# A change to a kernel

A Trainium2 kernel in raw Bass. Each change is traced through the code before it is run; then its result is given, and at the end why.

## The inputs

From the reference program:

~~~python
kernel_name = 'mk_decoder_preln_d4_seqx_r4_55d34e'
~~~

The reference program's inputs, by name, type and shape:

~~~text
x: float32 [8, 100, 256]
ctx_1024: float32 [8, 361, 256]
ctxb_2048x8: float32 [8, 361, 8]
mask_Bx1x1xS2_if1: int32 [8, 1, 1, 361]
mask_BxSxS2_bk0: bool [8, 100, 361]
L0_attn_w_q: float32 [16, 64, 256]
L0_attn_w_k: float32 [16, 64, 256]
L0_attn_w_v: float32 [16, 64, 256]
L0_attn_w_o: float32 [1024, 256]
L0_xattn_Wq: float32 [256, 256]
L0_xattn_bq: float32 [256]
L0_xattn_Wk: float32 [256, 256]
L0_xattn_bk: float32 [256]
L0_xattn_Wv: float32 [256, 256]
L0_xattn_bv: float32 [256]
L0_xattn_Wo: float32 [256, 256]
L0_xattn_bo: float32 [256]
L0_ffn_Ws1: float32 [256, 128]
L0_ffn_Ws2: float32 [128, 256]
L0_ffn_W1: float32 [8, 256, 128]
L0_ffn_W2: float32 [8, 128, 256]
L0_ffn_Wr: float32 [256, 8]
L1_attn_Wq: float32 [256, 256]
L1_attn_bq: float32 [256]
L1_attn_Wk: float32 [256, 256]
L1_attn_bk: float32 [256]
L1_attn_Wv: float32 [256, 256]
L1_attn_bv: float32 [256]
L1_attn_Wo: float32 [256, 256]
L1_attn_bo: float32 [256]
L1_xattn_Wq: float32 [256, 256]
L1_xattn_bq: float32 [256]
L1_xattn_Wk: float32 [256, 256]
L1_xattn_bk: float32 [256]
L1_xattn_Wv: float32 [256, 256]
L1_xattn_bv: float32 [256]
L1_xattn_Wo: float32 [256, 256]
L1_xattn_bo: float32 [256]
L1_ffn_gate_w: float32 [256, 8]
L1_ffn_gate_b: float32 [8]
L1_ffn_w1: float32 [8, 256, 1024]
L1_ffn_b1: float32 [8, 1024]
L1_ffn_w2: float32 [8, 1024, 256]
L1_ffn_b2: float32 [8, 256]
L1_ffn_ws1: float32 [256, 1024]
L1_ffn_bs1: float32 [1024]
L1_ffn_ws2: float32 [1024, 256]
L1_ffn_bs2: float32 [256]
L2_attn_delta: float32 [256, 2, 1]
L2_attn_alpha: float32 [256, 2, 1]
L2_attn_beta: float32 [256, 2, 1]
L2_attn_gamma: float32 [256, 2]
L2_attn_omega: float32 [256]
L2_xattn_Wq: float32 [256, 256]
L2_xattn_Wkv: float32 [512, 256]
L2_xattn_Wout: float32 [256, 256]
L2_ffn_Wr: float32 [8, 256]
L2_ffn_W1: float32 [8, 256, 1024]
L2_ffn_W2: float32 [8, 1024, 256]
L3_attn_q_c: float32 [64, 256]
L3_attn_beta: float32 [16]
L3_attn_Wq: float32 [256, 256]
L3_attn_bq: float32 [256]
L3_attn_Wk: float32 [256, 256]
L3_attn_bk: float32 [256]
L3_attn_Wv: float32 [256, 256]
L3_attn_bv: float32 [256]
L3_attn_Wo: float32 [256, 256]
L3_attn_bo: float32 [256]
L3_xattn_Wq: float32 [256, 256]
L3_xattn_Wk: float32 [256, 256]
L3_xattn_Wv: float32 [256, 256]
L3_xattn_Wo: float32 [256, 256]
L3_xattn_bo: float32 [256]
L3_ffn_Wg: float32 [256, 256]
L3_ffn_bg: float32 [256]
L3_ffn_We: float32 [8, 256, 256]
L3_ffn_be: float32 [8, 256]
~~~

## The kernel

This version passes the check below. Parts that the changes do not touch are left out, as marked.

~~~python
from contextlib import ExitStack
import numpy as np
import concourse.bass as bass
from concourse import mybir
B, S, E = 8, 100, 256
P = 128
KC = E // P
SKV = 361
CH = 121
NCH = 3
PADKV = CH * NCH
LAST = SKV - CH * (NCH - 1)
# ... lines 13 to 23 left out
class Net:
    def __init__(self, nc, ctx, dram):
        self.nc, self.ctx, self.dram = nc, ctx, dram
        self.x = ctx.enter_context(nc.sbuf_tensor("x", [S, B, E], F32))
        self.ident = ctx.enter_context(nc.sbuf_tensor("ident", [P, P], F32))
# ... lines 29 to 32 left out
        self.wide = ctx.enter_context(nc.psum_tensor("wide", [P, 4, 512], F32))
# ... lines 34 to 37 left out
    def sem(self, name):
        self.sems.append(self.nc.alloc_semaphore(name=name))
# ... lines 40 to 49 left out
def load_weights(sp, net, pairs, loaded):
    for tile, source in pairs:
        sp.dma_start(tile, source).then_inc(loaded, 16)
    return 16 * len(pairs)
# ... lines 54 to 79 left out
class Context:
# ... lines 81 to 84 left out
    def load(self, sp, net, which=(0, 1, 2)):
# ... lines 86 to 88 left out
    def wait(self, engine, b):
        for (b0, _), loaded in zip(self.parts, self.loaded):
            if b0 == b:
                engine.wait_ge(loaded, 16)
# ... lines 93 to 96 left out
class Ahead:
# ... lines 98 to 100 left out
        self.net = net
# ... lines 102 to 107 left out
    def bank(self, u):
# ... lines 109 to 111 left out
    def project(self, pe, what, u):
        kind, b, i = what
        bank, ctxt = self.bank(u), self.net.context.tile
        if kind == "k":
            for k in range(KC):
                last = pe.matmul(bank[:, 0:SKV], self.wk[:, k, i * P:(i + 1) * P], ctxt[:, b, k, :], start=k == 0, stop=k == KC - 1)
            return last
        for c in range(*self.V_PARTS[i]):
            at = (c - self.V_PARTS[i][0]) * E
            rows = self.rows_of(c)
            for k in range(KC):
                last = pe.matmul(bank[0:rows, at:at + E], ctxt[:, b, k, c * CH:c * CH + rows], self.wv[:, k, :], start=k == 0, stop=k == KC - 1)
        return last
    def copy(self, act, what, u):
        kind, b, i = what
        bank = self.bank(u)
# ... lines 128 to 132 left out
class Given:
    def __init__(self, net, ctx, name):
        self.kd = ctx.enter_context(net.nc.sbuf_tensor(name + "_kd", [P, B, KC, PADKV], F32))
        self.v1 = ctx.enter_context(net.nc.sbuf_tensor(name + "_v1", [CH, B, NCH, 16 * 17 + 32 - 17], F32))
# ... lines 137 to 145 left out
def l0_attn(net):
    nc, dram = net.nc, net.dram
    H, D = 16, 64
    HD = H * D
    MC = HD // P
    PAIRS = B // 2
    OCTETS = 2 * B
    PS = 2 * S
    J = MC // 2
    HALF = HD // 2
    order = [("xt", 0, 0)]
    order += [(w, 0, i) for w in "qk" for i in (0, 1)]
    early, late = {}, {}
    for o in range(OCTETS):
        pair, at = divmod(o, 4)
# ... lines 161 to 178 left out
    unit = {what: u for u, what in enumerate(order)}
    RING = 3
    with ExitStack() as ctx:
        def sb(name, shape, dt=F32):
            return ctx.enter_context(nc.sbuf_tensor("l0a_" + name, shape, dt))
# ... lines 184 to 188 left out
        qt, kt = sb("qt", [P, 2, MC, PS]), sb("kt", [P, 2, MC, PS])
# ... lines 190 to 194 left out
        pt = sb("pt", [S, 2, 2, J, S])
        yt = sb("yt", [P, 2, MC, S])
        sem = {n: net.sem("l0a_" + n) for n in (
            "x0_loaded", "x1_loaded", "ident_loaded", "qk0_loaded", "qk1_loaded", "causal_loaded", "wv_loaded", "wo_loaded",
            "var_ready", "std_ready", "xn_ready", "unit_psum", "unit0_free", "unit1_free", "unit2_free",
            "s_psum", "s_taken", "s_ready", "e_ready", "p_ready", "pt_psum", "pt_ready", "y_psum", "y_ready")}
        unit_free = [sem[f"unit{i}_free"] for i in range(RING)]
# ... lines 202 to 204 left out
            engine.wait_ge(sem["unit_psum"], unit[what] + 1)
        def wait_read(engine, what):
            engine.wait_ge(unit_free[unit[what] % RING], unit[what] // RING + 1)
        with nc.Block() as block:
# ... lines 209 to 211 left out
                sp.dma_start(net.ident[:], dram["ident"]).then_inc(sem["ident_loaded"], 16)
# ... lines 213 to 222 left out
            def _(pe):
                def project(what):
# ... lines 225 to 232 left out
                        pe.wait_ge(sem["xn_ready"], n + 1)
# ... lines 234 to 260 left out
                    last.then_inc(sem["unit_psum"], 1)
                def score(o):
# ... lines 263 to 269 left out
                    cols = slice(b % 2 * S, (b % 2 + 1) * S)
# ... lines 271 to 371 left out
                pool.wait_ge(sem["xn_ready"], 1)
                pool.memset(net.tiles.kt[:], -1.0)
            @block.vector
            def _(dve):
                def shift(o):
# ... lines 377 to 395 left out
                    last.then_inc(sem["xn_ready"], 1)
# ... lines 397 to 432 left out
def cross_attn16(net, name, rope=False, biases=False, key_mask=False, gate=False, fresh=False):
    nc, dram = net.nc, net.dram
    H, D, V, Q = 16, 16, 32, 4
    W = D + 1
    NQ = H // Q
    QUADS = B * NQ
    SCALE = D ** -0.5
    R = 32
    MASKED = -2.0 ** 100
    TURN = (2, 3, 0, 1)
# ... lines 443 to 449 stand in the diff
    with ExitStack() as ctx:
        def sb(n, shape, dt=F32):
            return ctx.enter_context(nc.sbuf_tensor(name + "_" + n, shape, dt))
        wk, wv, wq, wo = (None if fresh and n in ("wk", "wv") else sb(n, [P, KC, E]) for n in ("wk", "wv", "wq", "wo"))
        kd = net.given.kd if fresh else sb("kd", [P, B, KC, PADKV])
        both = sb("both", [P, 2 * B * KC * S])
        xt = both[:, 0:B * KC * S].rearrange("p (k b s) -> p k b s", k=KC, b=B)
        qt = both[:, B * KC * S:2 * B * KC * S].rearrange("p (b k s) -> p b k s", k=KC, b=B)
        sums = both[:].rearrange("p (b g s) -> p b g s", b=B, g=NQ)
        if biases:
            bq, bk = sb("bq", [P, KC]), sb("bk", [P, KC])
            bv = sb("bv", [P, KC] if rope else [P, E])
        if gate:
# ... lines 463 to 469 stand in the diff
            maskrow = sb("maskrow", [B, KC, PADKV])
            dram_mask = nc.dram_tensor(name + "_mask", (B, KC, PADKV), F32).ap()
# ... lines 472 to 480 stand in the diff
        mx = sb("mx", [S, 2, P])
# ... lines 482 to 484 left out
        delta = sb("delta", [S, 2, E])
# ... lines 486 to 492 stand in the diff
            "back_psum", "y_ready", "yt_psum", "yt_ready", "out_psum", "out_done")}
        unit_free = [sem[f"unit{i}_free"] for i in range(4)]
# ... lines 495 to 500 left out
        wide = net.wide
        scored = (net.turned[:, 0, :], net.turned[:, 1, :], net.summed[:, 0, :], net.summed[:, 1, :])
# ... lines 503 to 519 stand in the diff
        UNITS = len(order)
        def freed(bank):
# ... lines 522 to 529 stand in the diff
            return v_bank[c // 2][0:rows_of(c), b % 2, (c % 2) * E:(c % 2 + 1) * E].rearrange("s (h d) -> s h d", h=H)
        with nc.Block() as block:
            @block.sync
            def _(sp):
# ... lines 534 to 540 stand in the diff
                    load_weights(sp, net, [(wv[:], dram[name + "_wv"])] + ([(bv[:], dram[name + "_bv"] if rope else dram[name + "_bv"].partition_broadcast(P))] if biases else []),
                                 sem["wv_loaded"])
                if key_mask:
                    load_weights(sp, net, [(maskrow[:].bitcast(I32), dram["key_mask"]), (valid[:].bitcast(I32), dram["key_words"].rearrange("p b c -> p (b c)"))], sem["words_loaded"])
                load_weights(sp, net, [(wq[:], dram[name + "_wq"])] + ([(bq[:], dram[name + "_bq"])] if biases else []), sem["wq_loaded"])
                if not fresh:
                    load_weights(sp, net, [(q4[W::R], dram["mask_on" if key_mask else "mask_off"])], sem["row_loaded"])
                load_weights(sp, net, [(wo[:], dram[name + "_wo"])] + ([(bo[:], dram[name + "_bo"].partition_broadcast(S))] if bo is not None else []), sem["wo_loaded"])
                if key_mask:
# ... lines 550 to 552 left out
                    for jj in range(2):
                        sp.dma_start(kt[W::R, jj], dram_mask.partition_broadcast(Q)).then_inc(sem["mask_spread"], 16)
                def spread_queries(half):
                    if fresh and half == 0:
                        sp.wait_ge(sem["q4_clear"], 1)
                    sp.wait_ge(sem["q_ready"], KC * (half + 1))
                    for j in range(0, P // D, 1 if fresh else 2):
                        to = R * (j % Q) + 1
                        sp.dma_start(q4[to:to + D, j // Q, half * HALF:(half + 1) * HALF], qt[j * D:(j + 1) * D, half * HALF:(half + 1) * HALF]).then_inc(q_spread[half], 16)
                def spread_keys(group):
                    b0, b1 = GROUPS[group]
                    if fresh:
                        sp.wait_ge(sem["kt_clear"], b1 // 2)
                    else:
                        sp.wait_ge(sem["kt_clear"], 1)
                        sp.wait_ge(sem["k_ready"], KC * b1)
                    for j in range(0, P // D, 1 if fresh else 2):
                        to = R * (j % Q) + 1
                        sp.dma_start(kt[to:to + D, j // Q, b0:b1], kd[j * D:(j + 1) * D, b0:b1]).then_inc(kt_spread[group], 16)
# ... lines 572 to 577 left out
            def _(pe):
                keep_busy(pe, net, 18 if fresh else 12)
                def project(what):
                    u = unit[what]
                    kind, b, m = what
                    bank = wide[:, u % 4, :]
                    if u >= 4:
                        pe.wait_ge(unit_free[u % 4], u // 4)
                    if kind == "k":
                        for k in range(KC):
                            last = pe.matmul(bank[:, 0:SKV], wk[:, k, m * P:(m + 1) * P], ctxt[:, b, k, :], start=k == 0, stop=k == KC - 1)
                    elif kind == "some":
                        pe.wait_ge(sem["valid_ready"], 1)
                        last = pe.matmul(bank[:, 0:B * NCH], ones[:], valid[:], start=True, stop=True)
                    elif kind == "x":
                        pe.wait_ge(sem["xn_ready"], 2 * b + 2)
# ... lines 594 to 610 stand in the diff
                        pe.wait_ge(v_free, b - 1)
                    for c in range(NCH):
                        bank = v_bank[c // 2][0:rows_of(c), b % 2, (c % 2) * E:(c % 2 + 1) * E]
                        for k in range(KC):
                            last = pe.matmul(bank, ctxt[:, b, k, c * CH:c * CH + rows_of(c)], wv[:, k, :], start=k == 0, stop=k == KC - 1)
# ... lines 616 to 673 left out
                def project_y(b):
# ... lines 675 to 680 left out
                        last = pe.matmul(net.turned[0:S, b % 2, 0:E], yt[:, b % 2, k, :], wo[:, k, :], start=k == 0, stop=k == KC - 1)
# ... lines 682 to 700 stand in the diff
                                project(("some", 0, 0))
                            for a in range(HALF):
# ... lines 703 to 711 stand in the diff
                            for m in range(KC):
                                project(("q", t - 2, m))
                if fresh:
                    for a in range(HALF):
                        project(("x", a, 0))
# ... lines 717 to 722 left out
                for bank in range(4):
                    pe.wait_ge(unit_free[bank], freed(bank))
# ... lines 725 to 757 left out
            def _(act):
                norm_stats_scalar(act, net, sem["var_ready"], sem["std_ready"])
                act.preload_act_table(ACT.Exp)
# ... lines 761 to 769 stand in the diff
                    act.drain().then_inc(sem["k_ready"], 1)
                def turned_x(a):
                    u = unit["x", a, 0]
                    act.wait_ge(sem["unit_psum"], u + 1)
                    act.activation(xt[:, :, 2 * a:2 * a + 2, :], wide[:, u % 4, 0:2 * KC * S].rearrange("p (k c s) -> p k c s", k=KC, c=2),
                                   ACT.Copy).then_inc(unit_free[u % 4], 1)
                    act.drain().then_inc(sem["xt_ready"], 1)
                def values(b):
                    act.wait_ge(sem["v_psum"], b + 1)
                    for c in range(NCH):
                        last = act.activation(values_of(b, c), values_psum(b, c), ACT.Copy)
                    last.then_inc(sem["v_ready"], 1)
                def gated(b):
                    act.wait_ge(sem["v_taken"], b + 1)
# ... lines 784 to 795 stand in the diff
                    if t == 1:
                        if rope:
# ... lines 798 to 810 left out
                def exps(n, turns):
                    for j in turns:
# ... lines 813 to 816 left out
                        act.activation(pt[:, h % 8], scored[j][0:CH, 0:NCH * S].rearrange("s (c t) -> s c t", c=NCH), ACT.Exp).then_inc(sem["p_ready"], 1)
# ... lines 818 to 827 left out
                def take(n):
                    act.wait_ge(sem["w_psum"], n + 1)
                    act.activation(sums[:, n // NQ, n % NQ, :], scored[0][:, LOW:LOW + S], ACT.Copy).then_inc(sem["sums_ready"], 1)
                if rope:
                    values(B - 1)
                if gate:
                    gated(B - 1)
                for n in range(QUADS + 2):
                    if n < QUADS:
# ... lines 837 to 844 left out
            def _(pool):
# ... lines 846 to 860 left out
                if fresh:
                    pool.wait_ge(sem["xn_ready"], B)
                    pool.memset(q4[:], 0.0)
                    pool.drain().then_inc(sem["q4_clear"], 1)
# ... lines 865 to 870 stand in the diff
                        to = R * (j % Q) + 1
                        pool.dma_start(q4[to:to + D, j // Q, half * HALF:(half + 1) * HALF], qt[j * D:(j + 1) * D, half * HALF:(half + 1) * HALF]).then_inc(q_pool[half], 16)
                def spread_keys(group):
                    b0, b1 = GROUPS[group]
                    pool.wait_ge(sem["k_ready"], KC * b1)
# ... lines 876 to 882 stand in the diff
                    spread_queries(1)
# ... lines 884 to 899 stand in the diff
                for b in range(B):
                    dve.bn_aggr(net.moments[:, b, :], net.stats[:, b, :])
                dve.drain()
# ... lines 903 to 911 stand in the diff
                for b in range(B):
                    normalise(dve, net, xn[:, b, :], b).then_inc(sem["xn_ready"], 1)
# ... lines 914 to 929 left out
                def values(b):
                    dve.wait_ge(sem["v_psum"], b + 1)
                    for c in range(NCH):
# ... lines 933 to 937 left out
                def queries(half, m):
# ... lines 939 to 972 stand in the diff
                    if not rope and not fresh and 2 <= t < B - 1:
                        values(t)
                    if key_mask and t == 1:
                        u = unit["some", 0, 0]
# ... lines 977 to 994 stand in the diff
                                      wide[0:S, 2 * pair:2 * pair + 2, 0:SKV], X_AX, ALU.max).then_inc(sem["m_ready"], 1)
                def with_maxima(n):
                    b, g = n // NQ, n % NQ
                    dve.wait_ge(sem["mt_psum"], n + 1)
                    if n + 1 < QUADS:
                        dve.wait_ge(sem["s_psum"], Q * (n + 2))
# ... lines 1001 to 1004 left out
                def got(b):
# ... lines 1006 to 1009 left out
                def divide(b):
                    if b >= 2:
                        dve.wait_ge(sem["yt_psum"], b - 1)
                    dve.tensor_tensor(y[:, b % 2], got(b)[:, :, 0:D], rs[:, b % 2].unsqueeze(2).broadcast_to([S, H, D]), ALU.mult).then_inc(sem["y_ready"], 1)
# ... lines 1014 to 1044 left out
def l2_cross(net):
    nc, dram = net.nc, net.dram
    D = 64
    SCALE = D ** -0.5
    HALF = B // 2
    COLS = HALF * S
    STEPS = KC * B
    kt, v = net.ahead.kt, net.ahead.v
    order = [("x", a, 0) for a in range(HALF)] + [("q", half, m) for half in range(2) for m in range(KC)]
    unit = {what: u for u, what in enumerate(order)}
    RING = 4
    def rows_of(c):
        return CH if c < NCH - 1 else LAST
    with ExitStack() as ctx:
        def sb(n, shape, dt=F32):
            return ctx.enter_context(nc.sbuf_tensor("l2x_" + n, shape, dt))
# ... lines 1061 to 1064 left out
        xt, qt = sb("xt", [P, KC, B, S]), sb("qt", [P, KC, B, S])
# ... lines 1066 to 1069 left out
        pt = sb("pt", [CH, 2, 2, NCH, S])
        yt = sb("yt", [P, 2, KC, S])
        sem = {n: net.sem("l2x_" + n) for n in (
            "wq_loaded", "wo_loaded", "words_loaded", "var_ready", "std_ready", "cleared", "xn_ready",
            "unit_psum", "unit0_free", "unit1_free", "unit2_free", "unit3_free", "s_psum", "m_ready", "e_ready", "p_ready", "t_psum", "pt_ready",
            "y_psum", "yt_ready", "out_psum", "out_done")}
        unit_free = [sem[f"unit{i}_free"] for i in range(RING)]
# ... lines 1077 to 1086 left out
        with nc.Block() as block:
# ... lines 1088 to 1093 left out
            def _(pe):
                keep_busy(pe, net, 12)
                def project(what):
                    kind, b, i = what
                    u = unit[what]
                    out = ring[u % RING]
                    if u >= RING:
                        pe.wait_ge(unit_free[u % RING], u // RING)
                    if kind == "x":
                        pe.wait_ge(sem["xn_ready"], 2 * b + 2)
                        for c in range(2):
                            for k in range(KC):
                                last = pe.transpose(out[:, (2 * k + c) * S:(2 * k + c + 1) * S], xn[:, 2 * b + c, k * P:(k + 1) * P], net.ident[0:S, 0:S])
                    else:
                        wait_read(pe, ("x", 2 * b + 1, 0))
                        for k in range(KC):
                            last = pe.matmul(out[:, 0:COLS], wq[:, k, i * P:(i + 1) * P],
                                             xt[:, k, b * HALF:(b + 1) * HALF, :].rearrange("p b s -> p (b s)"), start=k == 0, stop=k == KC - 1)
                    last.then_inc(sem["unit_psum"], 1)
# ... lines 1113 to 1171 left out
                    act.wait_ge(sem["unit_psum"], u + 1)
# ... lines 1173 to 1176 left out
                    act.wait_ge(sem["unit_psum"], u + 1)
# ... lines 1178 to 1216 left out
                    normalise(dve, net, xn[:, b, :], b).then_inc(sem["xn_ready"], 1)
                def copy_q(half, m):
                    u = unit["q", half, m]
                    dve.wait_ge(sem["unit_psum"], u + 1)
# ... lines 1221 to 1255 left out
def top_two_vector(dve, net, t, gap_ready, exp_ready, both=None, both_ready=None):
# ... lines 1257 to 1281 left out
        self.which = sb("which", [S, B, 8], U32)
# ... lines 1283 to 1290 left out
def l0_ffn(net):
    nc, dram = net.nc, net.dram
# ... lines 1293 to 1295 left out
    HALF = B * S // 2
    with ExitStack() as ctx:
        def sb(n, shape, dt=F32):
            return ctx.enter_context(nc.sbuf_tensor("l0f_" + n, shape, dt))
# ... lines 1300 to 1313 left out
        sem = {n: net.sem("l0f_" + n) for n in (
            "loaded", "w0", "w1", "w2", "var_ready", "std_ready", "xn_ready", "xt_psum", "xt_ready", "l_psum",
            "gap_ready", "exp_ready", "h_psum", "h_ready", "y_psum", "y_added")}
        wide, turned, summed = net.wide, net.turned, net.summed
# ... lines 1318 to 1336 left out
                    pe.wait_ge(sem["xn_ready"], b + 1)
                    if b >= 2:
                        pe.wait_ge(sem["xt_ready"], b - 1)
# ... lines 1340 to 1344 left out
                    pe.wait_ge(sem["xt_ready"], b + 1)
# ... lines 1346 to 1375 left out
                                   ACT.Copy).then_inc(sem["xt_ready"], 1)
# ... lines 1377 to 1394 left out
                    normalise(dve, net, xn[:, b % 2, :], b).then_inc(sem["xn_ready"], 1)
# ... lines 1396 to 1422 left out
def l1_attn(net):
    nc, dram = net.nc, net.dram
    H, D, V, Q, R = 16, 16, 32, 4, 32
    NQ = H // Q
    HALF = B // 2
    with ExitStack() as ctx:
        def sb(n, shape, dt=F32):
            return ctx.enter_context(nc.sbuf_tensor("l1a_" + n, shape, dt))
# ... lines 1431 to 1441 left out
        unit = sb("unit", [S, 2 * E])
# ... lines 1443 to 1446 left out
        shift = sb("shift", [S, 1])
# ... lines 1448 to 1454 left out
        sem = {n: net.sem("l1a_" + n) for n in (
            "loaded", "var_ready", "std_ready", "xn_ready", "xt_psum", "xt_ready", "qkv_psum", "qkv_ready", "sq_ready", "sum_ready",
            "root_ready", "qk_ready", "qkt_psum", "qkt_ready", "qm_ready", "cos_psum", "den_ready", "wt_ready", "w_psum", "sums_ready",
            "back_psum", "y_ready", "yt_psum", "yt_ready", "out_psum", "out_done")}
        wide, turned, summed = net.wide, net.turned, net.summed
        def bank_and_place(h):
            return (h % 8) // 2, 2 * (h // 8) + h % 2
        with nc.Block() as block:
# ... lines 1463 to 1466 left out
            def _(pe):
                keep_busy(pe, net, 18)
                def turn_x(b, slot, first):
                    pe.wait_ge(sem["xn_ready"], b + 1)
                    if not first:
                        pe.wait_ge(sem["xt_ready"], b - 1)
# ... lines 1473 to 1478 left out
                    pe.wait_ge(sem["xt_ready"], b + 1)
# ... lines 1480 to 1529 left out
                def project(b):
                    pe.wait_ge(sem["yt_ready"], b + 1)
                    for k in range(KC):
                        last = pe.matmul(summed[0:S, 1, E:2 * E], yt[:, b % 2, k, :], wo[:, k, :], start=k == 0, stop=k == KC - 1)
                    last.then_inc(sem["out_psum"], 1)
# ... lines 1535 to 1555 left out
            def _(act):
# ... lines 1557 to 1560 left out
                                   turned[:, slot, 0:KC * S].rearrange("p (k s) -> p k s", k=KC), ACT.Copy).then_inc(sem["xt_ready"], 1)
# ... lines 1562 to 1570 left out
                def scores(b, pair):
                    banks = slice(2 * pair, 2 * pair + 2)
                    got = wide[0:S, banks, 0:NQ * S]
# ... lines 1574 to 1624 left out
                    normalise(dve, net, xn[:, slot, :], b).then_inc(sem["xn_ready"], 1)
# ... lines 1626 to 1702 left out
    nc, dram = net.nc, net.dram
# ... lines 1704 to 1720 left out
        def sb(n, shape, dt=F32):
            return ctx.enter_context(nc.sbuf_tensor("l1f_" + n, shape, dt))
# ... lines 1723 to 1725 left out
        before, ones = sb("before", [S, S]), sb("ones", [S, P])
# ... lines 1727 to 1732 left out
        zeros = sb("zeros", [P, E])
# ... lines 1734 to 1755 left out
        sem = {n: net.sem("l1f_" + n) for n in (
            "loaded", "shared_loaded", "w0", "w1", "w2", "r0", "r1", "r2", "zeros_ready", "cleared", "var_ready", "std_ready", "xn_ready",
            "xt_psum", "xt_ready", "l_psum", "gap_ready", "exp_ready", "both_ready", "count_psum", "tiles_ready", "place_ready",
            "scattered", "sh_psum", "sh_ready", "sy_psum", "sy_added", "rt_psum", "rt_ready", "h_psum", "h_ready",
            "y_psum", "y_ready", "stored0", "stored1", "wk_loaded", "wv_loaded", "unit_psum", "unit0_free", "unit1_free", "unit2_free", "unit3_free")}
        unit_free = [sem[f"unit{i}_free"] for i in range(4)]
        gathered = [net.sem(f"l1f_gathered{i}") for i in range(TOP * B)]
        wide, turned, summed = net.wide, net.turned, net.summed
# ... lines 1764 to 1817 left out
                    pe.wait_ge(sem["xt_ready"], b + 1)
# ... lines 1819 to 1822 left out
                    pe.wait_ge(sem["xn_ready"], b + 1)
                    if b >= 2:
                        pe.wait_ge(sem["xt_ready"], b - 1)
# ... lines 1826 to 1883 left out
                def project(u):
                    if u >= 4:
                        pe.wait_ge(unit_free[u % 4], u // 4)
                    ahead.project(pe, units[u], u).then_inc(sem["unit_psum"], 1)
# ... lines 1888 to 2044 left out
        def sb(n, shape, dt=F32):
            return ctx.enter_context(nc.sbuf_tensor("l2a_" + n, shape, dt))
# ... lines 2047 to 2071 left out
                def project(u):
                    if u >= 4:
                        pe.wait_ge(unit_free[u % 4], u // 4)
                    ahead.project(pe, units[u], u).then_inc(sem["unit_psum"], 1)
# ... lines 2076 to 2171 left out
        def sb(n, shape, dt=F32):
            return ctx.enter_context(nc.sbuf_tensor("l2f_" + n, shape, dt))
# ... lines 2174 to 2253 left out
                def project(what):
                    kind, b, i = what
                    u = unit[what]
                    bank = wide[:, u % RING, :]
                    if u >= RING:
                        pe.wait_ge(unit_free[u % RING], u // RING)
                    if kind == "k":
                        if i == 0:
                            net.context.wait(pe, b)
                        for k in range(KC):
                            last = pe.matmul(bank[:, 0:SKV], wk[:, k, i * P:(i + 1) * P], net.context.tile[:, b, k, :], start=k == 0, stop=k == KC - 1)
                    else:
                        for c in range(*V_PARTS[i]):
                            at = (c - V_PARTS[i][0]) * E
                            for k in range(KC):
                                last = pe.matmul(bank[0:rows_of(c), at:at + E], net.context.tile[:, b, k, c * CH:c * CH + rows_of(c)], wv[:, k, :],
                                                 start=k == 0, stop=k == KC - 1)
                    last.then_inc(sem["unit_psum"], 1)
# ... lines 2272 to 2436 left out
def l3_attn(net):
# ... lines 2438 to 2457 left out
    with ExitStack() as ctx:
        def sb(n, shape, dt=F32):
            return ctx.enter_context(nc.sbuf_tensor("l3a_" + n, shape, dt))
# ... lines 2461 to 2465 left out
        bq, qs, sel = sb("bq", [P, 2, KC]), sb("qs", [P, 2, KC]), sb("sel", [P, 2])
# ... lines 2467 to 2474 left out
        kt, qt = sb("kt", [P, KC, TOKENS]), sb("qt", [P, KC, 2, TOKENS])
# ... lines 2476 to 2496 left out
        def copy_x(engine, what):
            u = unit[what]
            out = xt[:].rearrange("p k (s t) -> p k t s", t=T)[:, :, 2 * what[1]:2 * what[1] + 2, :]
            got = ring[u % RING][:, 0:2 * KC * S].rearrange("p (k c s) -> p k c s", k=KC, c=2)
# ... lines 2501 to 2505 left out
        with nc.Block() as block:
# ... lines 2507 to 2517 left out
            def _(pe):
                keep_busy(pe, net, 18)
                def project(what):
                    kind, n, i = what
                    u = unit[what]
                    out = ring[u % RING]
                    if u >= RING:
                        pe.wait_ge(unit_free[u % RING], u // RING)
                    if kind == "x":
                        pe.wait_ge(sem["xn_ready"], 2 * n + 2)
                        for k in range(KC):
                            for c in range(2):
                                last = pe.transpose(out[:, (2 * k + c) * S:(2 * k + c + 1) * S], xn[:, 2 * n + c, k * P:(k + 1) * P], net.ident[0:S, 0:S])
                    elif kind in "kq":
                        w = wk if kind == "k" else wq
                        t0, t1 = HALVES[n]
                        for k in range(KC):
                            last = pe.matmul(out[:, 0:t1 - t0], w[:, k, i * P:(i + 1) * P], xt[:, k, t0:t1], start=k == 0, stop=k == KC - 1)
                    elif kind == "a":
                        wait_read(pe, ("k", n, i // G))
                        rows = slice(R * (i % G), R * (i % G + 1))
                        t0, t1 = HALVES[n]
                        last = pe.matmul(out[:, 0:t1 - t0], qc[rows, i // G, :], kt[rows, i // G, t0:t1], start=True, stop=True)
                    elif kind == "v":
                        for k in range(KC):
                            last = pe.matmul(out[0:rows_of(n), 0:E], xt[:, k, tokens_of(n)], wv[:, k, :], start=k == 0, stop=k == KC - 1)
                    elif kind == "c":
                        for j in range(4 * i, 4 * i + 4):
                            pe.wait_ge(sem["cw_ready"], shifts["a", int(n >= 3), j] + 1)
                            last = pe.transpose(out[0:rows_of(n), j % 4 * P:(j % 4 + 1) * P], cwt[:, j, tokens_of(n)], net.ident[:])
                    last.then_inc(sem["unit_psum"], 1)
# ... lines 2549 to 2773 left out
            def _(dve):
# ... lines 2775 to 2784 left out
                def shift(n, j):
# ... lines 2786 to 2853 left out
def l3_ffn(net):
    nc, dram = net.nc, net.dram
    BANKS = NE * E // 512
    with ExitStack() as ctx:
        def sb(n, shape, dt=F32):
            return ctx.enter_context(nc.sbuf_tensor("l3f_" + n, shape, dt))
# ... lines 2860 to 2982 left out
def more_layouts(a, d, wide, col):
# ... lines 2984 to 3011 left out
    H, D, C = 16, 16, 64
# ... lines 3013 to 3024 left out
    at = np.arange(P)
# ... lines 3026 to 3059 left out
def _layouts(a):
# ... lines 3061 to 3088 left out
    words[:, 0:SKV] = a["mask_Bx1x1xS2_if1"].reshape(B, SKV)
    d["key_mask"] = np.stack([words] * KC, axis=1)
    d["key_words"] = words.reshape(B, NCH, CH).transpose(2, 0, 1)
    bits = np.zeros((B, S, -(-SKV // 4) * 4), np.bool_)
    bits[:, :, 0:SKV] = a["mask_BxSxS2_bk0"]
    d["query_mask"] = bits.view(np.int32)
    D = 16
# ... lines 3096 to 3107 stand in the diff
    return {k: np.ascontiguousarray(v) for k, v in d.items()}
# ... lines 3109 to 3118 left out
~~~

## The check

Each version is built for the chip and then run in the instruction-level simulator with its race detector on. The run must end, and the outputs must be finite and agree with the reference within bounds. A version can fail by a data race, a semaphore race, a deadlock, NaN or inf, wrong values, a read of memory that it has not written, or a refusal by the build. The simulator fills memory that was never written with NaN and refuses most reads of bytes that still belong to an earlier tile.

## Change 1, to the kernel above

~~~diff
--- before.py
+++ after.py
@@ -443,7 +443,6 @@
     LOW = 400
     HALF = B // 2
     COLS = HALF * S
-    CELLS = 6
     GROUPS = ((0, 2), (2, 4), (4, B))
     ctxt = None if fresh else net.context.tile
     kt, q4 = net.tiles.kt, net.tiles.q4
@@ -463,7 +462,6 @@
             energy = sb("energy", [CH, B * NCH, 8])
             gates = sb("gates", [CH, B * NCH])
         if rope:
-            swap = sb("swap", [P, P])
             cos, sin = sb("cos", [P, SKV]), sb("sin", [P, SKV])
         bo = sb("bo", [S, E]) if name + "_bo" in dram else None
         if key_mask:
@@ -472,9 +470,9 @@
             valid = sb("valid", [CH, B * NCH])
             ones, some = sb("ones", [CH, P]), sb("some", [P, B])
         xn = sb("xn", [S, B, E])
-        pt = sb("pt", [P, 2 * CELLS * COLS] if rope else [P, 2 * Q * NCH * S])
+        pt = sb("pt", [P, 3 * 2 * KC * COLS] if rope else [P, 2 * Q * NCH * S])
         if rope:
-            with_cos, with_sin = (pt[:, i * CELLS * COLS:(i + 1) * CELLS * COLS].rearrange("p (u s) -> p u s", u=CELLS) for i in range(2))
+            with_cos, with_sin, moved = (pt[:, i * 2 * KC * COLS:(i + 1) * 2 * KC * COLS].rearrange("p (u m s) -> p u m s", u=2, m=KC) for i in range(3))
         pt = pt[0:CH, 0:2 * Q * NCH * S].rearrange("p (h c s) -> p h c s", h=2 * Q, c=NCH)
         q2 = sb("q2", [P, 2, S])
         v1 = net.given.v1 if fresh else sb("v1", [CH, B, NCH, H * W + V - W])
@@ -486,7 +484,7 @@
         sem = {n: net.sem(name + "_" + n) for n in (
             "wk_loaded", "wv_loaded", "wq_loaded", "wo_loaded", "rope_loaded", "energy_loaded", "words_loaded", "row_loaded",
             "var_ready", "std_ready", "gate_sum", "gate_exp", "gate_ready", "ones_ready", "q4_clear", "kt_clear", "mask_ready", "mask_stored", "valid_ready",
-            "unit_psum", "unit0_free", "unit1_free", "unit2_free", "unit3_free", "xn_ready", "xt_ready", "rope_ready",
+            "unit_psum", "unit0_free", "unit1_free", "unit2_free", "unit3_free", "xn_ready", "xt_ready", "some_ready", "moved", "rotated",
             "v_psum", "v_taken", "v_ready", "k_ready", "q_ready", "kt0_spread", "kt1_spread", "kt2_spread", "q0_spread", "q1_spread",
             "kt0_pool", "kt1_pool", "kt2_pool", "q0_pool", "q1_pool", "mask_spread",
             "s_psum", "m_ready", "mt_psum", "q2_ready", "t_even", "t_odd", "p_ready", "w_psum", "sums_ready",
@@ -503,17 +501,13 @@
         v_bank = (net.turned, net.summed)
         SPREAD = 16 * (P // D) // (1 if fresh else 2)
         order = []
-        for t in range(B + 1):
-            if t < B and not fresh:
+        for t in range(B):
+            if not fresh:
                 order += [("k", t, m) for m in range(KC)]
-            if rope and t >= 1:
-                order += [("kr", t - 1, m) for m in range(KC)]
             if key_mask and t == 1:
                 order.append(("some", 0, 0))
             if t == 1:
                 order += [("x", a, 0) for a in range(HALF)]
-            if rope and t in (3, 4):
-                order += [("qr", t - 3, m) for m in range(KC)]
             if t in (2, 3):
                 order += [("q", t - 2, m) for m in range(KC)]
         unit = {what: u for u, what in enumerate(order)}
@@ -522,8 +516,13 @@
             return sum(u % 4 == bank for u in range(UNITS))
         def rows_of(c):
             return CH if c < NCH - 1 else LAST
-        def cell(kind, b, m):
-            return (KC * b + m) % 4 if kind in ("k", "kr") else 4 + m
+        turns_of = []
+        for t in range(B):
+            turns_of.append(("k", t))
+            if t in (2, 3):
+                turns_of.append(("q", t - 2))
+        place_of = {what: n for n, what in enumerate(turns_of)}
+        HALF_TURN = [i + D // 2 if i % D < D // 2 else i - D // 2 for i in range(32)]
         def values_of(b, c):
             return v1[0:rows_of(c), b, c, 0:H * W].rearrange("s (h w) -> s h w", w=W)[:, :, 0:D]
         def values_psum(b, c):
@@ -534,7 +533,7 @@
                 if not fresh:
                     load_weights(sp, net, [(wk[:], dram[name + "_wk"])] + ([(bk[:], dram[name + "_bk"])] if biases else []), sem["wk_loaded"])
                 if rope:
-                    load_weights(sp, net, [(cos[:], dram["rope_cos"]), (sin[:], dram["rope_sin"]), (swap[:], dram["rope_swap"])], sem["rope_loaded"])
+                    load_weights(sp, net, [(cos[:], dram["rope_cos"]), (sin[:], dram["rope_sin"])], sem["rope_loaded"])
                 if gate:
                     load_weights(sp, net, [(energy[:], dram["energy"])], sem["energy_loaded"])
                 if not fresh:
@@ -594,17 +593,11 @@
                         for c in range(2):
                             for k in range(KC):
                                 last = pe.transpose(bank[:, (2 * k + c) * S:(2 * k + c + 1) * S], xn[:, 2 * b + c, k * P:(k + 1) * P], net.ident[0:S, 0:S])
-                    elif kind == "q":
+                    else:
                         pe.wait_ge(sem["xt_ready"], 2 * b + 2)
                         for k in range(KC):
                             last = pe.matmul(bank[:, 0:COLS], wq[:, k, m * P:(m + 1) * P],
                                              xt[:, k, b * HALF:(b + 1) * HALF, :].rearrange("p b s -> p (b s)"), start=k == 0, stop=k == KC - 1)
-                    else:
-                        raw = unit["k" if kind == "kr" else "q", b, m]
-                        cols = SKV if kind == "kr" else COLS
-                        pe.wait_ge(unit_free[raw % 4], raw // 4 + 1)
-                        pe.matmul(bank[:, 0:cols], net.ident[:], with_cos[:, cell(*what), 0:cols], start=True, stop=False)
-                        last = pe.matmul(bank[:, 0:cols], swap[:], with_sin[:, cell(*what), 0:cols], start=False, stop=True)
                     last.then_inc(sem["unit_psum"], 1)
                 def values(b):
                     if b >= 2:
@@ -682,19 +675,13 @@
                     last.then_inc(sem["out_psum"], 1)
                 def project_context():
                     pe.wait_ge(sem["wk_loaded"], 32 if biases else 16)
-                    for t in range(B + 1 if rope else B):
-                        if t < B:
-                            net.context.wait(pe, t)
-                            for m in range(KC):
-                                project(("k", t, m))
+                    for t in range(B):
+                        net.context.wait(pe, t)
+                        for m in range(KC):
+                            project(("k", t, m))
                         if t == 1:
                             pe.wait_ge(sem["wv_loaded"], 32 if biases else 16)
                             values(0)
-                        if rope and t >= 1:
-                            if t == 1:
-                                pe.wait_ge(sem["rope_loaded"], 48)
-                            for m in range(KC):
-                                project(("kr", t - 1, m))
                         if t == 1:
                             values(1)
                             if key_mask:
@@ -703,9 +690,6 @@
                                 project(("x", a, 0))
                         if 2 <= t < B - 1:
                             values(t)
-                        if rope and t in (3, 4):
-                            for m in range(KC):
-                                project(("qr", t - 3, m))
                         if t in (2, 3):
                             if t == 2:
                                 pe.wait_ge(sem["wq_loaded"], 32 if biases else 16)
@@ -761,9 +745,9 @@
                 if biases:
                     act.wait_ge(sem["wk_loaded"], 32)
                 def keys(b, m):
-                    u = unit["kr" if rope else "k", b, m]
+                    u = unit["k", b, m]
                     act.wait_ge(sem["unit_psum"], u + 1)
-                    if biases and not rope:
+                    if biases:
                         act.activation(kd[:, b, m, 0:SKV], wide[:, u % 4, 0:SKV], ACT.Identity, bias=bk[:, m:m + 1]).then_inc(unit_free[u % 4], 1)
                     else:
                         act.activation(kd[:, b, m, 0:SKV], wide[:, u % 4, 0:SKV], ACT.Copy).then_inc(unit_free[u % 4], 1)
@@ -784,12 +768,9 @@
                     for c in range(NCH):
                         last = act.activation(values_of(b, c), values_of(b, c), ACT.Copy, scale=gates[0:rows_of(c), b * NCH + c:b * NCH + c + 1])
                     last.then_inc(sem["v_ready"], 1)
-                for t in range(B + 1 if rope else B):
+                for t in range(B):
                     if rope and t == 1:
                         values(0)
-                    if rope and t >= 1:
-                        for m in range(KC):
-                            keys(t - 1, m)
                     if not rope and not fresh:
                         for m in range(KC):
                             keys(t, m)
@@ -865,6 +846,22 @@
                     for pair in range(1, B // 2):
                         pool.memset(kt[:, :, 2 * pair:2 * pair + 2], -1.0)
                         pool.drain().then_inc(sem["kt_clear"], 1)
+                def rotated(kind, b):
+                    n = place_of[kind, b]
+                    pool.wait_ge(sem["moved"], n + 1)
+                    if kind == "k":
+                        pool.tensor_tensor(kd[:, b, :, 0:SKV], with_cos[:, n % 2, :, 0:SKV], moved[:, n % 2, :, 0:SKV], ALU.add).then_inc(sem["rotated"], 1)
+                        pool.drain().then_inc(sem["k_ready"], KC)
+                        return
+                    pool.tensor_tensor(with_cos[:, n % 2], with_cos[:, n % 2], moved[:, n % 2], ALU.add)
+                    if b == 0:
+                        pool.wait_ge(sem["some_ready"], 1)
+                    pool.drain()
+                    for m in range(KC):
+                        last = pool.tensor_tensor(qt[:, b * HALF:(b + 1) * HALF, m, :], with_cos[:, n % 2, m].rearrange("p (b s) -> p b s", b=HALF),
+                                                  some[:, b * HALF:(b + 1) * HALF].unsqueeze(2).broadcast_to([P, HALF, S]), ALU.mult)
+                    last.then_inc(sem["rotated"], 1)
+                    pool.drain().then_inc(sem["q_ready"], KC)
                 def spread_queries(half):
                     pool.wait_ge(sem["q_ready"], KC * (half + 1))
                     for j in range(1, P // D, 2):
@@ -876,7 +873,17 @@
                     for j in range(1, P // D, 2):
                         to = R * (j % Q) + 1
                         pool.dma_start(kt[to:to + D, j // Q, b0:b1], kd[j * D:(j + 1) * D, b0:b1]).then_inc(kt_pool[group], 16)
-                if not fresh:
+                if rope:
+                    for what in turns_of:
+                        rotated(*what)
+                        if what == ("k", 1):
+                            spread_keys(0)
+                        if what == ("k", 3):
+                            spread_keys(1)
+                        if what[0] == "q":
+                            spread_queries(what[1])
+                    spread_keys(2)
+                elif not fresh:
                     spread_keys(0)
                     spread_queries(0)
                     spread_keys(1)
@@ -884,16 +891,25 @@
                     spread_keys(2)
             @block.vector
             def _(dve):
-                def rotate(b, m):
-                    u = unit["k", b, m]
-                    at = cell("k", b, m)
-                    if b >= 2:
-                        dve.wait_ge(sem["unit_psum"], unit["kr", b - 2, m] + 1)
-                    dve.wait_ge(sem["unit_psum"], u + 1)
-                    dve.scalar_tensor_tensor(out=with_cos[:, at, 0:SKV], in0=wide[:, u % 4, 0:SKV], scalar=bk[:, m:m + 1], in1=cos[:],
-                                             op0=ALU.add, op1=ALU.mult)
-                    dve.scalar_tensor_tensor(out=with_sin[:, at, 0:SKV], in0=wide[:, u % 4, 0:SKV], scalar=bk[:, m:m + 1], in1=sin[:],
-                                             op0=ALU.add, op1=ALU.mult).then_inc(unit_free[u % 4], 1)
+                def rotate(kind, b):
+                    n = place_of[kind, b]
+                    if n >= 2:
+                        dve.wait_ge(sem["rotated"], n - 1)
+                    for m in range(KC):
+                        u = unit[kind, b, m]
+                        dve.wait_ge(sem["unit_psum"], u + 1)
+                        if kind == "k":
+                            got, shift, at = wide[:, u % 4, 0:SKV], bk[:, m:m + 1], slice(0, SKV)
+                            by_cos, by_sin = cos[:], sin[:]
+                            to_cos, to_sin = with_cos[:, n % 2, m, 0:SKV], with_sin[:, n % 2, m, 0:SKV]
+                        else:
+                            got, shift, at = wide[:, u % 4, 0:COLS].rearrange("p (b s) -> p b s", b=HALF), bq[:, m:m + 1], slice(0, COLS)
+                            by_cos, by_sin = (t[:, 0:S].unsqueeze(1).broadcast_to([P, HALF, S]) for t in (cos, sin))
+                            to_cos, to_sin = (t[:, n % 2, m].rearrange("p (b s) -> p b s", b=HALF) for t in (with_cos, with_sin))
+                        dve.scalar_tensor_tensor(out=to_sin, in0=got, scalar=shift, in1=by_sin, op0=ALU.add, op1=ALU.mult)
+                        dve.scalar_tensor_tensor(out=to_cos, in0=got, scalar=shift, in1=by_cos, op0=ALU.add, op1=ALU.mult).then_inc(unit_free[u % 4], 1)
+                    dve.drain()
+                    dve.stream_shuffle(moved[:, n % 2, :, at], with_sin[:, n % 2, :, at], HALF_TURN).then_inc(sem["moved"], 1)
                 for b in range(B):
                     dve.bn_stats(net.stats[:, b, :], net.x[:, b, :])
                 dve.drain()
@@ -903,9 +919,8 @@
                 dve.tensor_scalar(net.std[:], net.moments[:, :, 1:2], EPS, None, ALU.add).then_inc(sem["var_ready"], 1)
                 if rope:
                     dve.wait_ge(sem["wk_loaded"], 32)
-                    dve.wait_ge(sem["rope_loaded"], 48)
-                    for m in range(KC):
-                        rotate(0, m)
+                    dve.wait_ge(sem["rope_loaded"], 32)
+                    rotate("k", 0)
                 dve.wait_ge(sem["std_ready"], 1)
                 dve.reciprocal(net.rstd[:], net.std[:])
                 dve.drain()
@@ -939,34 +954,15 @@
                     u = unit["q", half, m]
                     got = wide[:, u % 4, 0:COLS].rearrange("p (b s) -> p b s", b=HALF)
                     dve.wait_ge(sem["unit_psum"], u + 1)
-                    if rope:
-                        at = cell("q", half, m)
-                        if half == 1:
-                            dve.wait_ge(sem["unit_psum"], unit["qr", 0, m] + 1)
-                        table = cos[:, 0:S].unsqueeze(1).broadcast_to([P, HALF, S])
-                        dve.scalar_tensor_tensor(out=with_cos[:, at, :].rearrange("p (b s) -> p b s", b=HALF), in0=got, scalar=bq[:, m:m + 1], in1=table,
-                                                 op0=ALU.add, op1=ALU.mult)
-                        table = sin[:, 0:S].unsqueeze(1).broadcast_to([P, HALF, S])
-                        dve.scalar_tensor_tensor(out=with_sin[:, at, :].rearrange("p (b s) -> p b s", b=HALF), in0=got, scalar=bq[:, m:m + 1], in1=table,
-                                                 op0=ALU.add, op1=ALU.mult).then_inc(unit_free[u % 4], 1)
-                        return
                     dst = qt[:, half * HALF:(half + 1) * HALF, m, :]
                     if biases:
                         dve.tensor_scalar(dst, got, bq[:, m:m + 1], SCALE, ALU.add, ALU.mult).then_inc(unit_free[u % 4], 1)
                     else:
                         dve.tensor_scalar(dst, got, SCALE, None, ALU.mult).then_inc(unit_free[u % 4], 1)
                     dve.drain().then_inc(sem["q_ready"], 1)
-                def rotated_queries(half, m):
-                    u = unit["qr", half, m]
-                    dve.wait_ge(sem["unit_psum"], u + 1)
-                    dve.scalar_tensor_tensor(out=qt[:, half * HALF:(half + 1) * HALF, m, :], in0=wide[:, u % 4, 0:COLS].rearrange("p (b s) -> p b s", b=HALF), scalar=SCALE,
-                                             in1=some[:, half * HALF:(half + 1) * HALF].unsqueeze(2).broadcast_to([P, HALF, S]),
-                                             op0=ALU.mult, op1=ALU.mult).then_inc(unit_free[u % 4], 1)
-                    dve.drain().then_inc(sem["q_ready"], 1)
                 for t in range(B):
                     if rope and t >= 1:
-                        for m in range(KC):
-                            rotate(t, m)
+                        rotate("k", t)
                     if not rope and not fresh and t == 1:
                         values(0)
                         values(1)
@@ -977,18 +973,18 @@
                         dve.wait_ge(sem["unit_psum"], u + 1)
                         dve.tensor_reduce(some[:], wide[:, u % 4, 0:B * NCH].rearrange("p (b c) -> p b c", c=NCH), X_AX, ALU.max).then_inc(unit_free[u % 4], 1)
                         dve.drain()
-                        dve.tensor_scalar(some[:], some[:], 0.0, None, ALU.is_gt)
+                        dve.tensor_scalar(some[:], some[:], 0.0, SCALE, ALU.is_gt, ALU.mult).then_inc(sem["some_ready"], 1)
                     if gate and t == 1:
                         dve.wait_ge(sem["gate_exp"], 1)
                         dve.tensor_scalar(gates[:], gates[:], 1.0, None, ALU.add)
                         dve.drain()
                         dve.reciprocal(gates[:], gates[:]).then_inc(sem["gate_ready"], 1)
-                    if rope and t in (3, 4):
-                        for m in range(KC):
-                            rotated_queries(t - 3, m)
                     if t in (2, 3):
-                        for m in range(KC):
-                            queries(t - 2, m)
+                        if rope:
+                            rotate("q", t - 2)
+                        else:
+                            for m in range(KC):
+                                queries(t - 2, m)
                 def highest(n, pair):
                     dve.wait_ge(sem["s_psum"], Q * n + 2 * pair + 2)
                     dve.tensor_reduce(mx[:, n % 2, :].rearrange("s (i r) -> s i r", r=R)[:, 2 * pair:2 * pair + 2, 0:1],
@@ -3096,12 +3092,8 @@
     r = np.arange(P) % D
     inv = (1.0 / np.float32(10000.0) ** (np.arange(0, D, 2, dtype=np.float32) / np.float32(D))).astype(np.float32)
     angle = (np.arange(SKV, dtype=np.float32)[None, :] * inv[r % (D // 2)][:, None]).astype(np.float32)
-    d["rope_cos"], d["rope_sin"] = np.cos(angle), np.sin(angle)
-    swap = np.zeros((P, P), np.float32)
-    for p in range(P):
-        lower = r[p] < D // 2
-        swap[p + D // 2 if lower else p - D // 2, p] = -1.0 if lower else 1.0
-    d["rope_swap"] = swap
+    to_lower = np.where(r < D // 2, np.float32(1), np.float32(-1))
+    d["rope_cos"], d["rope_sin"] = np.cos(angle), np.sin(angle) * to_lower[:, None]
     rows = np.minimum(np.arange(PADKV), SKV - 1)
     d["energy"] = a["ctxb_2048x8"][:, rows].reshape(B * NCH, CH, 8).transpose(1, 0, 2)
     more_layouts(a, d, wide, col)
~~~

### Trace

1. Hunks in order.
 - CELLS and `swap` go.
 - `pt` under rope becomes three thirds, `with_cos`, `with_sin` and `moved`, each [P, 2, 2, 400].
 - `rope_ready` gives way to `some_ready`, `moved` and `rotated`.
 - `order` loses the kr/qr units; `turns_of`, `place_of` and `HALF_TURN` appear.
 - SP loads two rope tables instead of three.
 - PE loses the kr/qr matmuls and the 48 wait.
 - ACT loses the rope `keys`, and its loop runs to B.
 - Pool gains `rotated`, which writes `kd` and `qt`, and puts its spreads between the rotations.
 - DVE gets the new `rotate`, a shuffle, and a `some` that carries SCALE.
 - The sine table carries the sign.

2. Space. Old `pt` was 2*6*400 = 4800 floats and new is 3*2*2*400 = 4800. `swap`, 128 floats, is gone. No growth; closed.

3. Do the values match? Old lower row p received `-1.0` times with_sin[p+8], and an upper row received +with_sin[p-8]. The new table has factor -1 for r >= 8 and +1 for r < 8. `HALF_TURN` maps i to i+8 or i-8, within each 32 rows and within each head of 16. Thus moved[p] = -x·sin from p+8 for a lower row, and +x·sin for an upper one. The permutation is its own inverse, so its direction does not matter. `some` is now 0 or 0.25, and `qt` is the rotated sum times it, as the old SCALE times `some`. Equal.

4. Units. k0: 0,1; k1: 2,3; some: 4; x: 5-8; k2: 9,10; q0: 11,12; k3: 13,14; q1: 15,16; k4 to k7: 17-24. PE issues in that order. Unit 4 waits `unit_free[0]` >= 1, from DVE's k0; unit 6 waits bank 2 >= 1, from DVE's k1; unit 8 waits bank 0 >= 2, from the `some` reduction. Unit 9 waits unit 5, freed by ACT's `turned_x`. The last, unit 24, waits bank 0 >= 6, the release of unit 20. Each unit has one increment, and a unit's matmul follows the previous release of its bank, so different engines' increments cannot change places. Closed.

5. Could DVE and Pool wait in a circle? `turns_of` is k0, k1, k2, q0, k3, q1, k4, k5, k6, k7, places 0 to 9, which is DVE's call order. DVE at n=2 waits `rotated` >= 1, given by Pool's k0 on `moved` >= 1. At n=9 it waits 8. Pool's q0 needs `some_ready`, set by DVE at t=1, before q0 is rotated. Pool's `spread_keys(0)` waits `k_ready` >= 4, which its own drains for k0 and k1 gave; `spread_queries(0)` waits `q_ready` >= 2, also its own. Groups 1 and 2 wait 8 and 16, given after k3 and k7. No cycle among printed lines.

6. Does the ACT loop ending at B lose something? The trip t = B held keys(7), now Pool's work. `values(B - 1)` stands after the loop. Part of the loop body is left out, so nothing further is claimed.

7. Operands. `stream_shuffle` reads [P, 2, 361] or [P, 2, 400] from SBUF; both blocks were just written over the same `at`. Pool operands `kd`, `with_cos`, `moved`, `qt` and `some` are all SBUF; the Trainium skill bars GpSimd only from PSUM. The q broadcast [P, 4, 100] matches `qt[:, half, m, :]`. `then_inc(..., KC)` adds 2 from a drain; the Trainium skill's key constraints speak of steps of 1 for compute semaphores, which leaves a small doubt. The totals, 16 and 4, agree with the readers.

8. Neighbours. In `rotate`, both scalar_tensor_tensor results are followed by `dve.drain()` before the shuffle, and `moved` is raised by the shuffle, so `with_cos` is also complete for Pool. In Pool's q branch the in-place add is followed by `pool.drain()` before the multiply. The next use of a slot is behind `rotated` >= n-1, i.e. Pool's finish of place n-2. The second q half relies on the earlier `some_ready` wait on the same queue. `bq` is ordered through PE's `wq_loaded` wait and `unit_psum`. The `rope_loaded` wait of 32 equals two loads. Closed.

9. Who writes the same bytes after the rotation? `pt = pt[0:CH, 0:2 * Q * NCH * S]` is floats 0 to 2400 of the same buffer. `with_cos` is 0 to 1600: slot 0 at 0-800, slot 1 at 800-1600. ACT's `act.activation(pt[:, h % 8], ...)` writes 300 floats per head: the first quad covers 0-1200 and the second 1200-2400. Does something order those writes after the last `with_cos` reads?

10. In the old code the readers were PE's kr and qr matmuls, which sat on PE before any score, so every exp followed them. Now the last readers are Pool's adds for k6 (place 8, slot 0) and k7 (place 9, slot 1). Possible orderings:
 - DVE's `rotate("k", 7)` waits `rotated` >= 8, so places 0 to 7 are done; 8 and 9 are not covered.
 - `pe.wait_ge(unit_free[bank], freed(bank))` is met by `to_cos` on DVE, which comes before the shuffle and before Pool's add.
 - `highest` on DVE follows DVE's own rotations, hence the last shuffle, but not Pool's add.
 - `rotated` is awaited nowhere else, as the name is new.
 - The remaining path is `k_ready` >= 16, then spread of group 2, then `kt2_spread` or `kt2_pool`.

11. Does the first score wait for group 2? The score lines are left out. The three groups ((0, 2), (2, 4), (4, B)) have separate semaphores, which indicates a wait per group where batches 0, 2 and 4 start. Under that use, quads n = 0 to 15 need only groups 0 and 1, whose spreads sit after k1 and k3 on Pool, before k6. Query spread 1 also sits before k4. Then exp of quad 0 writes floats 0-1200 while Pool's k6 add reads slot 0 (361 of each 400 floats) and k7 reads slot 1 from 800, unordered.

12. `with_sin` slot 0 at 1600-2400 also overlaps `pt`, but its last reader is DVE's shuffle, before DVE's `highest` in DVE program order and before `m_ready`, on which the exps depend through the maxima. `moved` starts at 3200, outside `pt`. `sums` over `qt`: batches 4 to 7 come after both query spreads that their scores need. These close.

13. Weighing. Arithmetic, banks, counts and slots agree. The remaining exposure is ACT's exp writes to `pt` against Pool's late reads of `with_cos`, a pair whose only possible ordering is an unseen wait for key group 2 before the first exps. A lesser doubt is the increment by 2 on a drain. The forecast is a data race on the reused `pt` buffer.

Verdict before the run: it fails with a data race (chance of passing: 36 in 100).

### Result

The version failed with a data race.

~~~text
RaceCondition: Single-core race (core 0)
WRITE(l0x_pt) without proper synchronization with prior op READ(l0x_pt) which is Pool instruction #41, but this WRITE is only synchronized with Pool instructions through #40.
Prior Instruction I-3522 :  PL TensorTensor wait:S[l0x_moved]>=9 out=[dt.float32@l0x_kd_set+4356:[[5808, 128], [363, 2], [1, 361]]] in=[dt.float32@l0x_pt_set:[[4800, 128], [400, 2], [1, 361]], dt.float32@l0x_pt_set+3200:[[4800, 128], [400, 2], [1, 361]]] op=AluOpType.add  update:S[l0x_rotated]++1
Current Instruction I-2993 : ACT Activation wait:S[l0x_t_even]>=1 out=[dt.float32@l0x_pt_set:[[4800, 121], [1, 300]]] in=[dt.float32@turned_set:[[1024, 121], [1, 300]], 0, 1, 0] func=ActivationFunctionType.Exp  update:S[l0x_p_ready]++1
~~~

## Trying a fix

Steps 10 and 11 found it: Pool #41, waiting `moved` >= 9, is place 8, the k6 add (offset 4356 = 6*726), reading `with_cos` slot 0 at 0; ACT's 300-float exp overwrites it, synchronized only through #40. ACT must await all ten `rotated` increments, covering k7 too.

~~~diff
--- before.py
+++ after.py
@@ -812,4 +812,5 @@
                 if rope:
                     values(B - 1)
+                    act.wait_ge(sem["rotated"], len(turns_of))
                 if gate:
                     gated(B - 1)
~~~

Ten places each raise `rotated` once, so the wait for 10 puts every Pool read of `with_cos` and `moved` before ACT's first exp. Pool reaches 10 through DVE and PE work that needs only ACT's earlier copies, so no circle shows among printed lines. What remains is a second race in left-out lines, perhaps where `sums` reuses `qt`, or a wrong value that the race hid. Passing is likely. Chance of passing: 85 in 100.

The patched version passed the check.

The run confirms that the race is gone and no second one shows; no chip ran it. The wait cures the fault and gives up overlap: heads 0 and 1 write floats 0 to 600, outside slot 1, so they needed k6 but not k7. The forecast's "needs only ACT's earlier copies" is false: `dve.wait_ge(sem["std_ready"], 1)`, ahead of later rotations, needs ACT's statistics too. No other place to mend shows.

## Why change 1 failed

The rule comes from the code: `pt` and `with_cos` share one buffer, so each exponential must wait for Pool's last read of the `with_cos` bytes that it overwrites. In the earlier passing kernel the readers were PE's matmuls for "kr" and "qr", and ACT's `keys` waited on `unit_psum` for the last of them before ACT's first exponential.

A chip could be harmed too (not run): the Trainium skill says engines are independent and only semaphores order them, so an early exponential could corrupt the keys of batch 6.

The trace in hindsight. Steps 9 to 11 decided it, and they hold. Recounted: `pt` is 8 * 300 = 2400 floats, slot 0 is 0 to 800, and unit 24 waits for 6 releases of bank 0.

Step 11 rested on left-out score lines and guessed a wait per key group. The message confirms that the first exponential is not ordered after k6. It names no k7 pair; a race there with heads further on is likely.

Step 7's doubt, the drain that adds 2, is settled for the build and simulator only, since the patched version keeps it and passes.

To carry over. When the last reader of a reused buffer moves to another engine, find the wait that orders the buffer's next writer after that engine's final read of the bytes it overwrites. Do not rely on the slot-reuse wait, which here stops two places short.
